# A change to a kernel

A Trainium2 kernel in raw Bass. Each change is traced through the code before it is run; then its result is given, and at the end why.

## The inputs

From the reference program:

~~~python
kernel_name = 'mk_flamingo_gated_d2_seqx_r8_8b016d'
~~~

The reference program's inputs, by name, type and shape:

~~~text
x: float32 [32, 128, 128]
ctx_1024: float32 [32, 77, 128]
g_xattn: float32 [2]
g_ffn: float32 [2]
L0_xattn_Wq: float32 [128, 512]
L0_xattn_Wk: float32 [128, 512]
L0_xattn_Wv: float32 [128, 512]
L0_xattn_Wo: float32 [512, 128]
L0_xattn_bo: float32 [128]
L0_ffn_Wr: float32 [8, 128]
L0_ffn_br: float32 [8]
L0_ffn_Wl1: float32 [8, 128, 512]
L0_ffn_bl1: float32 [8, 512]
L0_ffn_Wl2: float32 [8, 256, 128]
L0_ffn_bl2: float32 [8, 128]
L0_ffn_biases_N: float32 [8]
L1_xattn_Wq: float32 [128, 128]
L1_xattn_bq: float32 [128]
L1_xattn_Wk: float32 [128, 128]
L1_xattn_bk: float32 [128]
L1_xattn_Wv: float32 [128, 128]
L1_xattn_bv: float32 [128]
L1_xattn_Wo: float32 [128, 128]
L1_xattn_bo: float32 [128]
L1_ffn_router_w: float32 [8, 128]
L1_ffn_w1: float32 [8, 128, 256]
L1_ffn_w2: float32 [8, 256, 128]
~~~

## The kernel

This version passes the check below. Parts that the changes do not touch are left out, as marked.

~~~python
from contextlib import ExitStack
import concourse.bass as bass
from concourse import mybir
ALU = mybir.AluOpType
ACT = mybir.ActivationFunctionType
AX = mybir.AxisListType
F32 = mybir.dt.float32
F32R = mybir.dt.float32r
U32 = mybir.dt.uint32
P = 128
EPS = 1e-5
PSUM_BANK = 512
PSUM_BANKS = 8
class Lane:
# ... lines 15 to 17 left out
    def wait(self, *tickets):
        for ticket in tickets:
            if ticket is not None and self.waited.get(ticket[0], 0) < ticket[1]:
                self.waited[ticket[0]] = ticket[1]
                self.steps.append(("wait", *ticket, 0))
    def run(self, emit, *tickets, signal=None, by=1):
        self.wait(*tickets)
        self.steps.append(("do", emit, signal, by))
        if signal is None:
            return None
        self.semaphore(signal)
        self.counts[signal] = self.counts.get(signal, 0) + by
        return signal, self.counts[signal]
    def play(self, eng):
        for kind, what, arg, by in self.steps:
            if kind == "wait":
                eng.wait_ge(self.semaphore(what), arg)
            else:
                ins = what(eng)
                if arg is not None:
                    ins.then_inc(self.semaphore(arg), by)
def flamingo_two_layers(nc, a, out):
    x_dram, ctx_dram = a["x"], a["ctx_1024"]
    NSEQ, SEQ, D = x_dram.shape
    _, NKEY, _ = ctx_dram.shape
    INNER0 = a["L0_xattn_Wq"].shape[1]
    NEXP, _, TWOH0 = a["L0_ffn_Wl1"].shape
    HID1 = a["L1_ffn_w1"].shape[2]
    DK0, DK1 = 64, 8
    NH0, NH1 = INNER0 // DK0, D // DK1
    GS = 4
    NG = NSEQ // GS
    GT = GS * SEQ
    GK = GS * NKEY
    CTX_ROWS = NSEQ * NKEY
    CTX_BLOCKS = (CTX_ROWS + P - 1) // P
    ROW1 = 32
    UH = 8
    assert SEQ == P and D == P and GT == PSUM_BANK and NH0 == UH and NH1 == 2 * UH
    assert TWOH0 == 4 * P and HID1 == 2 * P and NEXP == 8
    with ExitStack() as stack:
        def sbuf(name, shape, dt=F32):
            return stack.enter_context(nc.sbuf_tensor(name, shape, dt))
        semaphores = {}
        def semaphore(name):
            if name not in semaphores:
                semaphores[name] = stack.enter_context(nc.semaphore(name))
# ... lines 65 to 71 left out
        def load(lane, dst, src, name, scattered=False):
            return lane.run(lambda e: e.dma_start(dst, src, allow_slow_non_contiguous=scattered),
                            signal="in_" + name, by=16)
        x_res = sbuf("x_res", [P, NSEQ, D])
        ident = sbuf("ident", [P, P])
        iota8 = sbuf("iota8", [P, NEXP])
# ... lines 78 to 96 stand in the diff
        up_l = sbuf("up_l", [P, NEXP, TWOH0], F32R)
        down = [sbuf("down0", [P, NEXP, 2, D]), sbuf("down1", [P, NEXP, 2, D])]
        up_bias = sbuf("up_bias", [P, NEXP, 4])
        down_bias = sbuf("down_bias", [P, D])
        router = [sbuf(f"router{l}", [P, NEXP]) for l in (0, 1)]
        router_h = [sbuf(f"router{l}_h", [P, NEXP], F32R) for l in (0, 1)]
        router_l = [sbuf(f"router{l}_l", [P, NEXP], F32R) for l in (0, 1)]
        router_b = sbuf("router_b", [P, NEXP])
        select_b = sbuf("select_b", [P, NEXP])
        stats = sbuf("stats", [P, 2, GS, 6])
        mean_var = sbuf("mean_var", [P, 2, GS, 2])
        rstd = sbuf("rstd", [P, 2, GS])
# ... lines 109 to 116 stand in the diff
        prob_t = sbuf("prob_t", [NKEY, 2, UH, SEQ])
        row_max = sbuf("row_max", [P, 2, UH])
        inv_sum = sbuf("inv_sum", [P, 2, NH1])
        o_sb = sbuf("o_sb", [P, 2, INNER0])
        o_t = sbuf("o_t", [P, 2, 4, SEQ])
        scores = sbuf("scores", [P, 2, GS, NEXP])
        ranked = sbuf("ranked", [P, 2, GS, NEXP])
        top_val = sbuf("top_val", [P, 2, GS, 8])
        top_idx = sbuf("top_idx", [P, 2, GS, 8], U32)
        top_idf = sbuf("top_idf", [P, 2, GS, 2])
        hot1 = sbuf("hot1", [P, 2, GS, NEXP])
        hot2 = sbuf("hot2", [P, 2, GS, NEXP])
        hot_d = sbuf("hot_d", [P, 2, GS, NEXP])
        hot_s = sbuf("hot_s", [P, 2, GS, NEXP])
        lead = sbuf("lead", [P, 2, GS])
        lead_w = sbuf("lead_w", [P, 2, GS])
        ew = sbuf("ew", [P, 2, GS, 32])
        ew_t = sbuf("ew_t", [P, 2, P])
# ... lines 135 to 140 stand in the diff
        def split_weight(lane, name, stage, hi, lo, *after):
            th = lane.run(lambda e: e.tensor_copy(hi, stage), *after, signal=name + "_hi")
            return lane.run(lambda e: e.tensor_tensor(lo, stage, hi.bitcast(F32), ALU.subtract), th,
                            signal=name + "_lo")
        raw = [view[:, i, j, :] for view in (acted, hidden) for i in (0, 1) for j in (0, 1)]
# ... lines 146 to 152 stand in the diff
        t_ctx_full = load(act, ctx_stage[:, 0:full_blocks, :],
                          ctx_flat[0:full_blocks * P, :].rearrange("(n p) d -> p n d", p=P), "ctx")
        tail = CTX_ROWS - full_blocks * P
        t_ctx_tail = load(act, ctx_stage[0:tail, full_blocks, :], ctx_flat[full_blocks * P:, :], "ctx_tail")
        raw_w = {}
        t_raw = {}
        for slot, (name, src) in enumerate((("wq0", a["L0_xattn_Wq"]), ("wk0", a["L0_xattn_Wk"]),
                                            ("wv0", a["L0_xattn_Wv"]))):
            raw_w[name] = raw[slot]
            t_raw[name] = load(sync, raw_w[name], src, name)
# ... lines 163 to 169 left out
        for slot, name in ((3, "Wq"), (4, "Wk")):
# ... lines 171 to 173 left out
        t_wv1 = load(sync, wv1[:, :], a["L1_xattn_Wv"], "wv1")
        t_bv1 = load(sync, bv1[:, :], a["L1_xattn_bv"].partition_broadcast(NKEY), "bv1")
# ... lines 176 to 179 left out
        t_mhalf = pool.run(lambda e: e.memset(minus_half[:, :], -0.5), signal="constants")
        t_const = t_mhalf
        for e8 in range(NEXP):
            t_const = pool.run(lambda e, e8=e8: e.memset(iota8[:, e8:e8 + 1], float(e8)), signal="constants")
# ... lines 184 to 198 stand in the diff
                                                          ALU.mult), t_g0, t_bo[l], signal="bo_gated")
                  for l in (0, 1)]
        GEN = (6, 7)
        gen_free = {6: None, 7: None}
        gen_turn = [0]
        def gen_bank():
            n = GEN[gen_turn[0] % 2]
            gen_turn[0] += 1
            return n, gen_free[n]
        t_ctx_t = []
        for first in range(0, CTX_BLOCKS, 4):
            n, free = gen_bank()
            last = min(first + 4, CTX_BLOCKS)
            for j in range(first, last):
                rows = min(P, CTX_ROWS - j * P)
                t = pe.run(lambda e, j=j, rows=rows, n=n, first=first: e.transpose(
                    banks[:, n, (j - first) * P:(j - first) * P + rows], ctx_stage[0:rows, j, :],
# ... lines 216 to 226 stand in the diff
        t_w = {}
        for name, hi, lo, lane in (("wq0", wq_h[0], wq_l[0], pool), ("wk0", wk_h[0], wk_l[0], dve)):
            t_w[name] = split_weight(lane, name, raw_w[name].rearrange("p (a b) -> p a b", a=4),
# ... lines 230 to 243 stand in the diff
        def load_experts(layer, after):
            width = TWOH0 if layer == 0 else HID1
            src_up = a["L0_ffn_Wl1"] if layer == 0 else a["L1_ffn_w1"]
            src_down = a["L0_ffn_Wl2"] if layer == 0 else a["L1_ffn_w2"]
            t_small["down", layer] = load(sync, down[layer][:, :, :, :],
                                          src_down.rearrange("e (t p) d -> p e t d", p=P), f"down{layer}")
            src_router = a["L0_ffn_Wr"] if layer == 0 else a["L1_ffn_router_w"]
            t_r = load(sync, router[layer][:, :], src_router.rearrange("n d -> d n"), f"router{layer}",
                       scattered=True)
            t_small["router", layer] = split_weight(pool, f"router{layer}", router[layer][:, :],
                                                    router_h[layer][:, :], router_l[layer][:, :], t_r)
            if layer == 0:
                load(sync, up_bias[:, :, :], a["L0_ffn_bl1"].rearrange("e (t p) -> p e t", p=P), "moe_bias",
                     scattered=True)
                for i in range(4):
                    load(sync, down_bias[32 * i:32 * i + NEXP, :], a["L0_ffn_bl2"], "moe_bias")
                load(sync, router_b[:, :], a["L0_ffn_br"].partition_broadcast(P), "moe_bias")
                t_small["bias"] = load(sync, select_b[:, :], a["L0_ffn_biases_N"].partition_broadcast(P),
                                       "moe_bias")
            for e8 in range(NEXP):
                slot = e8 % 2
                stage = up_raw[:, slot, 0:width]
                first_after = up_raw_free.get(slot)
                t_in = sync.run(lambda e, stage=stage, e8=e8: e.dma_start(stage, src_up[e8]), first_after,
                                *(after if e8 == 0 else ()), signal=f"in_up_slot{slot}", by=16)
                t_up[layer, e8] = split_weight(pool, "up_split", stage, up_h[:, e8, 0:width],
                                               up_l[:, e8, 0:width], t_in, *(after if e8 == 0 else ()))
                up_raw_free[slot] = t_up[layer, e8]
        x_ready = {b: t_x[b // GS] for b in range(NSEQ)}
        x_read = {b: None for b in range(NSEQ)}
# ... lines 274 to 301 stand in the diff
                                                      ident[:, :]), t_norm, free, t_ident,
                           signal="ln_transposed" if j == GS - 1 else None)
            ln_free[s] = t
            t_h = act.run(lambda e: e.activation(xt_h[:, s, :], banks[:, n, :], ACT.Copy), t, xt_done[s],
                          signal="xt_h")
            t_l = dve.run(lambda e: e.tensor_tensor(xt_l[:, s, :], banks[:, n, :], xt_h[:, s, :].bitcast(F32),
# ... lines 308 to 314 stand in the diff
            pe.run(lambda e: e.matmul(outp, wl, xh, start=False, stop=False))
            return pe.run(lambda e: e.matmul(outp, wh, xl, start=False, stop=True), signal=signal)
        S_BANK = (0, 1)
        PT_BANK = (2, 3)
        O_BANK = (4, 5)
        def attention(layer, state):
# ... lines 321 to 345 stand in the diff
                s = slot_of[g]
                n, free = gen_bank()
# ... lines 348 to 378 stand in the diff
                old = past(pv_done, last_unit(b - 2) if b >= 2 else -1)
                if layer == 0:
                    t = three_pass(banks[0:NKEY, n, :], ctx_th[:, c0:c0 + NKEY], ctx_tl[:, c0:c0 + NKEY],
                                   wv0_h[:, :], wv0_l[:, :], (free, ctx_ready(c0 + NKEY), t_w["wv0"]), "v_proj")
                    t = dve.run(lambda e: e.tensor_copy(
# ... lines 384 to 392 stand in the diff
                gen_free[n] = t
                v_ready[b] = t
# ... lines 395 to 408 stand in the diff
                p_view = prob[:, u % 2, :, :].rearrange("p (k s) n -> p k s n", k=2)
                t = dve.run(lambda e: e.tensor_reduce(m_view, s_view, AX.X, ALU.max), t, signal="row_max")
                t = dve.run(lambda e: e.tensor_tensor(
                    p_view, s_view, m_view.unsqueeze(3).to_broadcast([P, 2, 4, NKEY]), ALU.subtract), t,
                    past(pt_done, u - 2), signal="shifted")
                sub_done[u] = t
                exp_done[u] = act.run(lambda e: e.activation(prob[:, u % 2, :, :], prob[:, u % 2, :, :], ACT.Exp,
                                                             scale=SCALE), t, signal="exp")
            def transpose_prob(u):
                for k in (0, 1):
                    for place in range(4):
                        t = pe.run(lambda e, k=k, place=place: e.transpose(
                            banks[0:NKEY, PT_BANK[k], place * SEQ:(place + 1) * SEQ],
                            prob[:, u % 2, 4 * k + place, :], ident[:, :]),
                            exp_done[u], past(pt_copied, u - 1, k, first=state["pt_free"][k]),
                            signal="prob_transposed" if place == 3 else None)
                    dst = prob_t[:, u % 2, 4 * k:4 * k + 4, :].rearrange("p s n -> p (s n)")
                    if k == 0 or (layer == 1 and u % 2 == 0):
                        pt_copied[u, k] = act.run(lambda e, dst=dst, k=k: e.activation(
                            dst, banks[0:NKEY, PT_BANK[k], :], ACT.Copy), t, past(pv_done, u - 2), signal="prob_t_act")
                    else:
                        pt_copied[u, k] = dve.run(lambda e, dst=dst, k=k: e.tensor_copy(
                            dst, banks[0:NKEY, PT_BANK[k], :]), t, past(pv_done, u - 2), signal="prob_t_dve")
# ... lines 432 to 438 stand in the diff
                    else:
                        dst = banks[:, O_BANK[b % 2], head * DV1:(head + 1) * DV1]
                        old = past(norm_done, b - 2, first=state["o_free"])
# ... lines 442 to 448 stand in the diff
                s = b % 2
# ... lines 450 to 456 stand in the diff
                        past(ot_read, b - 2), signal="o_norm")
                else:
                    o_view = banks[:, O_BANK[s], 0:NH * DV1].rearrange("p (h d) -> p h d", d=DV1)
                    inv = inv_sum[:, s, :]
                    dst = o_sb[:, s, 0:D].rearrange("p (h d) -> p h d", d=DK)
                    t = dve.run(lambda e: e.reciprocal(inv, o_view[:, :, DK]), t, signal="inv_sum")
                    t = dve.run(lambda e: e.tensor_tensor(
                        dst, o_view[:, :, 0:DK], inv.unsqueeze(2).to_broadcast([P, NH, DK]), ALU.mult), t,
                        past(ot_read, b - 2), signal="o_norm")
                norm_done[b] = t
            def transpose_o(b):
                n, free = gen_bank()
# ... lines 469 to 480 left out
            def project_o(b):
                n, free = gen_bank()
                for blk in range(nblk_o):
                    t = pe.run(lambda e, blk=blk: e.matmul(banks[:, n, 0:D], o_t[:, b % 2, blk, :],
                                                           wo[layer][:, blk, :], start=blk == 0,
                                                           stop=blk == nblk_o - 1),
                               ot_ready[b], free, t_wo[layer], signal="y" if blk == nblk_o - 1 else None)
                y_done[b] = t
                t = dve.run(lambda e: e.scalar_tensor_tensor(
                    x_res[:, b, :], banks[:, n, 0:D], gates[:, layer:layer + 1], x_res[:, b, :],
                    ALU.mult, ALU.add), t, x_ready[b], t_g0, signal="x_attn")
                gen_free[n] = t
# ... lines 493 to 501 stand in the diff
                    task()
                    yield
# ... lines 504 to 509 stand in the diff
                        if u % per == 0 and b // GS + 1 < NG:
                            pending = list(prepare(b // GS + 1))
                        score(u)
# ... lines 513 to 515 left out
                    if u < U and half == 0:
                        v_proj(b)
                    if 0 <= u - 1 < U:
                        transpose_prob(u - 1)
# ... lines 520 to 525 stand in the diff
                        project_o(units[u - 4][0])
                    yield
                state["q_free"] = scores_done[U - 1]
                state["s_free"] = sub_done[U - 1]
                state["pt_free"] = (pt_copied[U - 1, 0], pt_copied[U - 1, 1])
                state["o_free"] = norm_done[NSEQ - 1]
# ... lines 532 to 534 left out
        def moe(layer, banks_free):
# ... lines 536 to 542 left out
            slot_of = {}
# ... lines 544 to 546 left out
            def route(g):
                s = slot_of[g]
                n, free = gen_bank()
                for j in range(GS):
                    th, tl = xt_h[:, s, j * P:(j + 1) * P], xt_l[:, s, j * P:(j + 1) * P]
                    t = three_pass(banks[:, n, j * NEXP:(j + 1) * NEXP], th, tl, router_h[layer][:, :],
                                   router_l[layer][:, :], (free, *xt_ready[s], t_small["router", layer]), "router")
                sc, rk = scores[:, s, :, :], ranked[:, s, :, :]
                lg = banks[:, n, 0:GS * NEXP].rearrange("p (j e) -> p j e", e=NEXP)
                old = past(acc_done, g - 2)
                if layer == 0:
                    bias3 = lambda v: v[:, :].unsqueeze(1).to_broadcast([P, GS, NEXP])
                    t = dve.run(lambda e: e.tensor_tensor(sc, lg, bias3(router_b), ALU.add), t, t_small["bias"], old,
                                signal="route")
                    gen_free[n] = t
                    t = dve.run(lambda e: e.tensor_tensor(rk, sc, bias3(select_b), ALU.add), t, signal="route")
                else:
# ... lines 564 to 580 stand in the diff
                t = pool.run(lambda e: e.tensor_tensor(hs, hd, sc, ALU.mult), t, signal="route_pool")
                t = dve.run(lambda e: e.tensor_reduce(lead[:, s, :], hs, AX.X, ALU.add), t, signal="route")
                t = act.run(lambda e: e.activation(lead_w[:, s, :], lead[:, s, :], ACT.Tanh, scale=0.5), t,
                            signal="route_act")
                t = pool.run(lambda e: e.tensor_scalar(lead_w[:, s, :], lead_w[:, s, :], 0.5, 0.5, ALU.mult,
                                                       ALU.add), t, signal="route_pool")
                t = pool.run(lambda e: e.tensor_tensor(
                    hs, hd, lead_w[:, s, :].unsqueeze(2).to_broadcast([P, GS, NEXP]), ALU.mult), t,
                    signal="route_pool")
                t = pool.run(lambda e: e.tensor_tensor(hs, hs, hot2[:, s, :, :], ALU.add), t, signal="route_pool")
                t = pool.run(lambda e: e.tensor_scalar(ew[:, s, :, 0:NEXP], hs, gate, None, ALU.mult), t, old,
                             past(ewt_read, g - 2) if layer == 0 else None, signal="route_pool")
                ew_ready[g] = t
            def down_biases(g):
                s = slot_of[g]
                n, free = gen_bank()
                t = pe.run(lambda e: e.transpose(banks[:, n, 0:P], ew[:, s, :, :].rearrange("p j e -> p (j e)"),
                                                 ident[:, :]), ew_ready[g], free, signal="ew_transposed")
                ewt_read[g] = t
# ... lines 600 to 610 stand in the diff
                    *[x_read[g * GS + j] for j in range(GS)], *[x_ready[g * GS + j] for j in range(GS)],
                    signal="x_down_bias")
                gen_free[m] = t
                for j in range(GS):
                    x_ready[g * GS + j] = t
            def up(g, e8):
                nonlocal up_last_read
                s = slot_of[g]
                h = e8 % 2
                last = g == NG - 1 and False
# ... lines 621 to 651 left out
            def down_proj(g, e8):
# ... lines 653 to 656 left out
                for j in range(GS):
                    for half in (0, 1):
                        t = pe.run(lambda e, j=j, half=half: e.matmul(
# ... lines 660 to 662 left out
                            signal="y_expert" if (j, half) == (GS - 1, 1) else None)
                hidden_read[h] = t
                for j in range(GS):
                    b = g * GS + j
                    x_ready[b] = dve.run(lambda e, j=j, b=b: e.scalar_tensor_tensor(
                        x_res[:, b, :], banks[:, n, j * D:(j + 1) * D], ew[:, s, j, e8:e8 + 1], x_res[:, b, :],
                        ALU.mult, ALU.add), t, ew_ready[g], x_ready[b], x_read[b], signal="x_moe")
                y_free[n] = (x_ready[g * GS + GS - 1],)
                acc_done[g] = x_ready[g * GS + GS - 1]
            def norm(g):
# ... lines 673 to 678 stand in the diff
                for i, (g, e8) in enumerate(order):
                    up(g, e8)
                    if i:
                        down_proj(*order[i - 1])
                        if order[i - 1][1] == NEXP - 1:
# ... lines 684 to 693 stand in the diff
            def finish(g):
                if layer == 0:
                    return
                t_out.append(sync.run(lambda e: e.dma_start(
                    out.rearrange("b p d -> p b d")[:, g * GS:(g + 1) * GS, :], x_res[:, g * GS:(g + 1) * GS, :]),
                    *[x_ready[g * GS + j] for j in range(GS)], signal="out", by=16))
# ... lines 700 to 706 left out
        state = {"q_free": t_ctx_all_transposed, "s_free": None, "pt_free": (None, None), "o_free": None}
        def att(layer):
            drive(attention(layer, state))
            pt = state["pt_free"]
            return (state["s_free"], *pt, state["o_free"])
        load_experts(0, ())
        split_layer1_attention_weights()
        free = att(0)
        m0, m0_free = moe(0, free)
        drive(m0)
        free, up_read = m0_free()
# ... lines 718 to 723 stand in the diff
        sync.wait(t_out[-1])
        block = stack.enter_context(nc.Block())
        @block.sync
# ... lines 727 to 762 left out
~~~

## The check

Each version is built for the chip and then run in the instruction-level simulator with its race detector on. The run must end, and the outputs must be finite and agree with the reference within bounds. A version can fail by a data race, a semaphore race, a deadlock, NaN or inf, wrong values, a read of memory that it has not written, or a refusal by the build. The simulator fills memory that was never written with NaN and refuses most reads of bytes that still belong to an earlier tile. The race detector takes semaphore waits and drains, with what follows from them, as order. Queue order serves between TensorE's matmuls and transposes, except in the row-tile case below; on another engine it does not order a compute instruction's write after an earlier compute instruction's read, whatever the distance. It also counts as data races, when nothing orders them, two engines on one PSUM bank and 32-partition quadrant, reads included; two matmuls from different row tiles of one tiling mode into one bank and quadrant; and two Pool instructions in which different Q7 cores both read or both write the same 16 partitions, the cores being counted from each operand's start partition. A wait on an engine's compute instruction covers its earlier compute instructions. Most reads of SBUF or PSUM bytes last written under another tensor's name are refused, padding included.

## Change 1, to the kernel above

~~~diff
--- before.py
+++ after.py
@@ -78,19 +78,19 @@
         gates_raw = sbuf("gates_raw", [P, 4])
         gates = sbuf("gates", [P, 4])
         minus_half = sbuf("minus_half", [P, GS])
-        ctx_t = sbuf("ctx_t", [P, CTX_ROWS])
         ctx_th = sbuf("ctx_th", [P, CTX_ROWS], F32R)
         ctx_tl = sbuf("ctx_tl", [P, CTX_ROWS], F32R)
-        wq_h = [sbuf(f"wq{l}_h", [P, 4, P], F32R) for l in (0, 1)]
-        wq_l = [sbuf(f"wq{l}_l", [P, 4, P], F32R) for l in (0, 1)]
-        wk_h = [sbuf(f"wk{l}_h", [P, 4, P], F32R) for l in (0, 1)]
-        wk_l = [sbuf(f"wk{l}_l", [P, 4, P], F32R) for l in (0, 1)]
+        BLOCKS = (INNER0 // P, 1)
+        wq_h = [sbuf(f"wq{l}_h", [P, BLOCKS[l], P], F32R) for l in (0, 1)]
+        wq_l = [sbuf(f"wq{l}_l", [P, BLOCKS[l], P], F32R) for l in (0, 1)]
+        wk_h = [sbuf(f"wk{l}_h", [P, BLOCKS[l], P], F32R) for l in (0, 1)]
+        wk_l = [sbuf(f"wk{l}_l", [P, BLOCKS[l], P], F32R) for l in (0, 1)]
         wv0_h = sbuf("wv0_h", [P, INNER0], F32R)
         wv0_l = sbuf("wv0_l", [P, INNER0], F32R)
         wv1 = sbuf("wv1", [P, D])
         wo = [sbuf("wo0", [P, 4, D]), sbuf("wo1", [P, 1, D])]
-        bq1 = sbuf("bq1", [P, 4])
-        bk1 = sbuf("bk1", [P, 4])
+        bq1 = sbuf("bq1", [P, 1])
+        bk1 = sbuf("bk1", [P, 1])
         bv1 = sbuf("bv1", [NKEY, D])
         bo = [sbuf("bo0", [P, D]), sbuf("bo1", [P, D])]
         up_h = sbuf("up_h", [P, NEXP, TWOH0], F32R)
@@ -109,8 +109,6 @@
         x_norm = sbuf("x_norm", [P, 2, GS, D])
         xt_h = sbuf("xt_h", [P, 2, GT], F32R)
         xt_l = sbuf("xt_l", [P, 2, GT], F32R)
-        q_t = sbuf("q_t", [P, 2, 4, GT])
-        k_t = sbuf("k_t", [P, 2, 4, GK])
         v0 = sbuf("v0", [NKEY, 2, NH0, DK0 + 1])
         v1 = sbuf("v1", [NKEY, 2, NH1, DK1 + 1])
         prob = sbuf("prob", [P, 2, UH, NKEY])
@@ -135,6 +133,13 @@
         acted = sbuf("acted", [P, 2, 2, GT])
         hidden = sbuf("hidden", [P, 2, 2, GT])
         up_raw = sbuf("up_raw", [P, 2, TWOH0])
+        layer0_only = ExitStack()
+        q0_t = layer0_only.enter_context(nc.sbuf_tensor("q0_t", [P, 2, 4, GT], F32))
+        k0_diag = layer0_only.enter_context(nc.sbuf_tensor("k0_diag", [P, 2, 4, GS, 2, NKEY], F32))
+        layer0_only.close()
+        q1_t = sbuf("q1_t", [P, 2, 2, GT], F32R)
+        k1_t = sbuf("k1_t", [P, 2, 2, GK], F32R)
+        k1_diag = sbuf("k1_diag", [P, 2, 2, NH1, NKEY], F32R)
         banks = stack.enter_context(nc.psum_tensor("banks", [P, PSUM_BANKS, PSUM_BANK], F32))
         def past(tickets, n, *rest, first=None):
             return first if n < 0 else tickets[(n, *rest) if rest else n]
@@ -146,7 +151,7 @@
         t_ctx = []
         ctx_flat = ctx_dram.rearrange("b k d -> (b k) d")
         full_blocks = CTX_ROWS // P
-        ctx_stage = q_t[:, :, :, :].rearrange("p a b c -> p (a b c)").rearrange("p (n d) -> p n d", d=D)
+        ctx_stage = q0_t[:, :, :, :].rearrange("p a b c -> p (a b c)").rearrange("p (n d) -> p n d", d=D)
         t_x = []
         xg = x_dram.rearrange("b p d -> p b d")
         t_x.append(load(sync, x_res[:, 0:GS, :], xg[:, 0:GS, :], "x0"))
@@ -184,15 +189,9 @@
         for t in (v0[:, :, :, DK0:], v1[:, :, :, DK1:]):
             t_const = pool.run(lambda e, t=t: e.memset(t, 1.0), signal="constants")
         t_const = pool.run(lambda e: e.memset(ew[:, :, :, :], 0.0), signal="constants")
-        t_zero1 = pool.run(lambda e: e.memset(bq1[:, :], 0.0), signal="bias_zero")
-        t_zero1 = pool.run(lambda e: e.memset(bk1[:, :], 0.0), signal="bias_zero")
-        t_bqk1 = []
-        for i in range(4):
-            for name, dst in (("bq", bq1), ("bk", bk1)):
-                src = a[f"L1_xattn_{name}"].rearrange("(b i d) -> i d b", i=4, d=DK1)[i]
-                t_bqk1.append(sync.run(lambda e, dst=dst, i=i, src=src: e.dma_start(
-                    dst[ROW1 * i:ROW1 * i + DK1, :], src, allow_slow_non_contiguous=True), t_zero1, signal="in_bqk1", by=16))
-        t_bqk1 = t_bqk1[-1]
+        load(sync, bq1[:, :], a["L1_xattn_bq"].rearrange("(p o) -> p o", o=1), "bqk1", scattered=True)
+        t_bqk1 = load(sync, bk1[:, :], a["L1_xattn_bk"].rearrange("(p o) -> p o", o=1), "bqk1", scattered=True)
+        t_k0_zero = pool.run(lambda e: e.memset(k0_diag[:, :, :, :, :, :], 0.0), signal="k0_zero")
         t_g0 = act.run(lambda e: e.activation(gates[:, :], gates_raw[:, :], ACT.Tanh), t_gates_x, t_gates_f,
                        signal="gates")
         t_bo_g = [pool.run(lambda e, l=l: e.tensor_scalar(bo[l][:, :], bo[l][:, :], gates[:, l:l + 1], None,
@@ -216,11 +215,13 @@
                     ident[0:rows, 0:rows]), free, t_ident, t_ctx_full, t_ctx_tail,
                     signal="ctx_transposed" if j == last - 1 else None)
             c0, c1 = first * P, min(last * P, CTX_ROWS)
-            t_full = act.run(lambda e, n=n, c0=c0, c1=c1: e.activation(ctx_t[:, c0:c1], banks[:, n, 0:c1 - c0],
-                                                                       ACT.Copy), t, signal="ctx_t")
-            gen_free[n] = t_full
-            t_ctx_t.append(split_weight(dve, "ctx_split", ctx_t[:, c0:c1], ctx_th[:, c0:c1], ctx_tl[:, c0:c1],
-                                        t_full))
+            th = act.run(lambda e, n=n, c0=c0, c1=c1: e.activation(ctx_th[:, c0:c1], banks[:, n, 0:c1 - c0],
+                                                                   ACT.Copy), t, signal="ctx_th")
+            tl = dve.run(lambda e, n=n, c0=c0, c1=c1: e.tensor_tensor(
+                ctx_tl[:, c0:c1], banks[:, n, 0:c1 - c0], ctx_th[:, c0:c1].bitcast(F32), ALU.subtract), th,
+                signal="ctx_tl")
+            gen_free[n] = tl
+            t_ctx_t.append(tl)
         t_ctx_all_transposed = t
         def ctx_ready(row_end):
             return t_ctx_t[min((row_end - 1) // (4 * P), len(t_ctx_t) - 1)]
@@ -230,14 +231,8 @@
                                      hi[:, :, :], lo[:, :, :], t_raw[name])
         t_w["wv0"] = split_weight(dve, "wv0", raw_w["wv0"], wv0_h[:, :], wv0_l[:, :], t_raw["wv0"])
         def split_layer1_attention_weights():
-            for name, hi, lo, slot in (("wq1", wq_h[1], wq_l[1], 5), ("wk1", wk_h[1], wk_l[1], 6)):
-                wide = raw[slot].rearrange("p (b i r) -> p b i r", b=4, i=4)
-                tz = pool.run(lambda e, wide=wide: e.memset(wide, 0.0), signal=name + "_wide")
-                src = raw_w[name].rearrange("p (b i d) -> p b i d", b=4, i=4)
-                tc = pool.run(lambda e, wide=wide, src=src: e.tensor_copy(wide[:, :, :, 0:DK1], src), tz,
-                              t_raw[name], signal=name + "_wide")
-                t_w[name] = split_weight(pool, name, raw[slot].rearrange("p (a b) -> p a b", a=4),
-                                         hi[:, :, :], lo[:, :, :], tc)
+            for name, hi, lo in (("wq1", wq_h[1], wq_l[1]), ("wk1", wk_h[1], wk_l[1])):
+                t_w[name] = split_weight(pool, name, raw_w[name], hi[:, 0, :], lo[:, 0, :], t_raw[name])
         up_raw_free = {}
         t_up = {}
         t_small = {}
@@ -274,28 +269,32 @@
         xt_done = {0: None, 1: None}
         xt_ready = {}
         norm_turn = [0]
-        def layernorm_group(g, keep=None):
+        def layernorm_group(g):
             s = norm_turn[0] % 2
             norm_turn[0] += 1
+            seqs = [g * GS + j for j in range(GS)]
+            for j, b in enumerate(seqs):
+                t_stats = dve.run(lambda e, b=b, j=j: e.bn_stats(stats[:, s, j, :], x_res[:, b, :]), x_ready[b],
+                                  signal="ln_stats")
+            for j in range(GS):
+                t_mv = dve.run(lambda e, j=j: e.bn_aggr(mean_var[:, s, j, :], stats[:, s, j, :]), t_stats,
+                               ln_free[s], signal="ln_mean_var")
+            t_eps = pool.run(lambda e: e.tensor_scalar(rstd[:, s, :], mean_var[:, s, :, 1], EPS, None, ALU.add),
+                             t_mv, ln_free[s], signal="ln_eps")
+            t_rstd = pool.run(lambda e: e.tensor_tensor(rstd[:, s, :], rstd[:, s, :], minus_half[:, :], ALU.pow),
+                              t_eps, t_mhalf, signal="ln_rstd")
+            norm_ready[s] = t_rstd
+            return s
+        def normalize(g, s):
             for j in range(GS):
                 b = g * GS + j
-                t = dve.run(lambda e, b=b, j=j: e.bn_stats(stats[:, s, j, :], x_res[:, b, :]), x_ready[b],
-                            signal="ln_stats")
-            for j in range(GS):
-                t = dve.run(lambda e, j=j: e.bn_aggr(mean_var[:, s, j, :], stats[:, s, j, :]), t, ln_free[s],
-                            signal="ln_mean_var")
-            t_eps = pool.run(lambda e: e.tensor_scalar(rstd[:, s, :], mean_var[:, s, :, 1], EPS, None, ALU.add),
-                             t, ln_free[s], signal="ln_eps")
-            t_rstd = pool.run(lambda e: e.tensor_tensor(rstd[:, s, :], rstd[:, s, :], minus_half[:, :], ALU.pow),
-                              t_eps, t_mhalf, signal="ln_rstd")
-            for j in range(GS):
-                b = g * GS + j
-                t = pool.run(lambda e, b=b, j=j: e.tensor_scalar(
+                t = dve.run(lambda e, b=b, j=j: e.tensor_scalar(
                     x_norm[:, s, j, :], x_res[:, b, :], mean_var[:, s, j, 0:1], rstd[:, s, j:j + 1],
-                    ALU.subtract, ALU.mult), t_rstd, x_ready[b], signal="ln_out")
+                    ALU.subtract, ALU.mult), norm_ready[s], ln_free[s], x_ready[b], signal="ln_out")
                 x_read[b] = t
-            t_norm = t
-            ln_free[s] = t
+            norm_ready[s] = t
+        def transpose_norm(s):
+            t_norm = norm_ready[s]
             n, free = gen_bank()
             for j in range(GS):
                 t = pe.run(lambda e, j=j: e.transpose(banks[:, n, j * P:(j + 1) * P], x_norm[:, s, j, :],
@@ -308,7 +307,7 @@
                                                     ALU.subtract), t_h, xt_done[s], signal="xt_l")
             gen_free[n] = t_l
             xt_ready[s] = (t_h, t_l)
-            return s
+        norm_ready = {}
         ln_free = {0: None, 1: None}
         def three_pass(outp, wh, wl, xh, xl, tickets, signal):
             pe.run(lambda e: e.matmul(outp, wh, xh, start=True, stop=False), *tickets)
@@ -321,25 +320,19 @@
             DK = (DK0, DK1)[layer]
             NH = (NH0, NH1)[layer]
             DV1 = DK + 1
-            ROWT = (DK0, ROW1)[layer]
             HALVES = NH // UH
             v_sb = (v0, v1)[layer]
             SCALE = float(DK) ** -0.5
             nblk_o = (4, 1)[layer]
             def heads(half):
-                for place in range(4):
-                    for k in (0, 1):
-                        if layer == 0:
-                            yield k * 4 + place, 2 * place + k, place, DK0 * k, k, place
-                        else:
-                            i = 2 * half + k
-                            yield k * 4 + place, 4 * place + i, place, ROW1 * i, k, place
+                for slot in range(UH):
+                    yield slot, UH * half + slot, slot // 4, slot % 4
             units = [(b, h) for b in range(NSEQ) for h in range(HALVES)]
             q_ready, k_ready, v_ready = {}, {}, {}
             scores_done = {}
             pv_done, prob_t_read = {}, {}
             sub_done, exp_done, pt_done, pt_copied, norm_done, ot_ready, y_done = {}, {}, {}, {}, {}, {}, {}
-            ot_read = {}
+            ot_read, k1_copied = {}, {}
             last_unit = lambda b: b * HALVES + HALVES - 1
             slot_of = {}
             def q_block(g, blk):
@@ -348,31 +341,52 @@
                 old = past(scores_done, last_unit(g * GS - GS - 1) if g >= 2 else -1, first=state["q_free"])
                 t = three_pass(banks[:, n, :], wq_h[layer][:, blk, :], wq_l[layer][:, blk, :],
                                xt_h[:, s, :], xt_l[:, s, :], (free, *xt_ready[s], t_w[f"wq{layer}"]), "q_proj")
-                if blk == 3:
+                if blk == nblk_o - 1:
                     xt_done[s] = t
                 if layer == 0:
-                    t = act.run(lambda e: e.activation(q_t[:, g % 2, blk, :], banks[:, n, :], ACT.Copy), t, old,
+                    t = act.run(lambda e: e.activation(q0_t[:, g % 2, blk, :], banks[:, n, :], ACT.Copy), t, old,
                                 signal="q_t")
                 else:
-                    t = act.run(lambda e: e.activation(q_t[:, g % 2, blk, :], banks[:, n, :], ACT.Identity,
-                                                       bias=bq1[:, blk:blk + 1]), t, old, t_bqk1, signal="q_t")
+                    t = act.run(lambda e: e.activation(q1_t[:, g % 2, 0, :], banks[:, n, :], ACT.Identity,
+                                                       bias=bq1[:, 0:1]), t, old, t_bqk1, signal="q_t")
+                    t = dve.run(lambda e: e.scalar_tensor_tensor(
+                        q1_t[:, g % 2, 1, :], banks[:, n, :], bq1[:, 0:1], q1_t[:, g % 2, 0, :].bitcast(F32),
+                        ALU.add, ALU.subtract), t, old, t_bqk1, signal="q_tl")
                 gen_free[n] = t
                 q_ready[g] = t
             def k_block(g, blk):
                 c0 = g * GK
                 n, free = gen_bank()
-                old = past(scores_done, last_unit(g * GS - GS - 1) if g >= 2 else -1, first=state["q_free"])
                 t = three_pass(banks[:, n, 0:GK], wk_h[layer][:, blk, :], wk_l[layer][:, blk, :],
                                ctx_th[:, c0:c0 + GK], ctx_tl[:, c0:c0 + GK],
                                (free, ctx_ready(c0 + GK), t_w[f"wk{layer}"]), "k_proj")
                 if layer == 0:
-                    t = act.run(lambda e: e.activation(k_t[:, g % 2, blk, :], banks[:, n, 0:GK], ACT.Copy), t, old,
-                                signal="k_t")
+                    old = past(scores_done, last_unit(g * GS - GS - 1) if g >= 2 else -1, first=t_k0_zero)
+                    for k in (0, 1):
+                        rows = slice(DK0 * k, DK0 * (k + 1))
+                        t = act.run(lambda e, k=k, rows=rows: e.activation(
+                            k0_diag[rows, g % 2, blk, :, k, :],
+                            banks[rows, n, 0:GK].rearrange("p (j n) -> p j n", n=NKEY), ACT.Copy), t if k == 0 else None,
+                            old, signal="k_t")
                 else:
-                    t = act.run(lambda e: e.activation(k_t[:, g % 2, blk, :], banks[:, n, 0:GK], ACT.Identity,
-                                                       bias=bk1[:, blk:blk + 1]), t, old, t_bqk1, signal="k_t")
+                    old = past(k1_copied, g * GS - GS - 1 if g >= 2 else -1, first=state["q_free"])
+                    t = act.run(lambda e: e.activation(k1_t[:, g % 2, 0, :], banks[:, n, 0:GK], ACT.Identity,
+                                                       bias=bk1[:, 0:1]), t, old, t_bqk1, signal="k_t")
+                    t = dve.run(lambda e: e.scalar_tensor_tensor(
+                        k1_t[:, g % 2, 1, :], banks[:, n, 0:GK], bk1[:, 0:1], k1_t[:, g % 2, 0, :].bitcast(F32),
+                        ALU.add, ALU.subtract), t, old, t_bqk1, signal="k_tl")
                 gen_free[n] = t
                 k_ready[g] = t
+            def spread_k(b):
+                g, j = b // GS, b % GS
+                for h in range(NH):
+                    rows = slice(DK1 * h, DK1 * (h + 1))
+                    t = sync.run(lambda e, h=h, rows=rows: e.dma_start(
+                        k1_diag[rows, b % 2, :, h, :].bitcast(F32),
+                        k1_t[rows, g % 2, :, j * NKEY:(j + 1) * NKEY].bitcast(F32)),
+                        k_ready[g], past(scores_done, last_unit(b - 2) if b >= 2 else -1, first=state["k1_zero"]),
+                        signal=f"k1_diag{b % 2}", by=16)
+                k1_copied[b] = t
             def v_proj(b):
                 c0 = b * NKEY
                 n, free = gen_bank()
@@ -384,9 +398,10 @@
                         v0[:, b % 2, :, 0:DK0], banks[0:NKEY, n, :].rearrange("p (h d) -> p h d", d=DK0)),
                         t, old, signal="v")
                 else:
-                    t = pe.run(lambda e: e.matmul(banks[0:NKEY, n, 0:D], ctx_t[:, c0:c0 + NKEY], wv1[:, :],
-                                                  start=True, stop=True), free, ctx_ready(c0 + NKEY), t_wv1,
-                               signal="v_proj")
+                    pe.run(lambda e: e.matmul(banks[0:NKEY, n, 0:D], ctx_th[:, c0:c0 + NKEY].bitcast(F32),
+                                              wv1[:, :], start=True, stop=False), free, ctx_ready(c0 + NKEY), t_wv1)
+                    t = pe.run(lambda e: e.matmul(banks[0:NKEY, n, 0:D], ctx_tl[:, c0:c0 + NKEY].bitcast(F32),
+                                                  wv1[:, :], start=False, stop=True), signal="v_proj")
                     t = dve.run(lambda e: e.tensor_tensor(
                         v1[:, b % 2, :, 0:DK1], banks[0:NKEY, n, 0:D].rearrange("p (h d) -> p h d", d=DK1),
                         bv1[:, :].rearrange("p (h d) -> p h d", d=DK1), ALU.add), t, old, t_bv1, signal="v")
@@ -395,14 +410,24 @@
             def score(u):
                 b, half = units[u]
                 g, j = b // GS, b % GS
-                for slot, head, blk, row, k, place in heads(half):
-                    t = pe.run(lambda e, blk=blk, row=row, k=k, place=place: e.matmul(
-                        banks[:, S_BANK[k], place * NKEY:(place + 1) * NKEY],
-                        q_t[row:row + ROWT, g % 2, blk, j * SEQ:(j + 1) * SEQ],
-                        k_t[row:row + ROWT, g % 2, blk, j * NKEY:(j + 1) * NKEY],
-                        start=True, stop=True, tile_position=(row, 0)),
-                        q_ready[g], k_ready[g], past(sub_done, u - 1, first=state["s_free"]),
-                        signal="scores" if (slot % 4, k) == (3, 1) else None)
+                tok = slice(j * SEQ, (j + 1) * SEQ)
+                free = past(sub_done, u - 1, first=state["s_free"])
+                if layer == 0:
+                    for blk in range(4):
+                        c0 = 2 * (blk % 2) * NKEY
+                        t = pe.run(lambda e, blk=blk, c0=c0: e.matmul(
+                            banks[:, S_BANK[blk // 2], c0:c0 + 2 * NKEY], q0_t[:, g % 2, blk, tok],
+                            k0_diag[:, g % 2, blk, j, :, :].rearrange("p h n -> p (h n)"), start=True, stop=True),
+                            q_ready[g], k_ready[g], free, signal="scores" if blk == 3 else None)
+                else:
+                    passes = [(0, 0, 0), (0, 1, 0), (0, 0, 1), (0, 1, 1), (1, 0, 0), (1, 0, 1)]
+                    for i, (q_part, k_part, k) in enumerate(passes):
+                        h0 = UH * half + 4 * k
+                        t = pe.run(lambda e, q_part=q_part, k_part=k_part, k=k, h0=h0: e.matmul(
+                            banks[:, S_BANK[k], 0:4 * NKEY], q1_t[:, g % 2, q_part, tok],
+                            k1_diag[:, b % 2, k_part, h0:h0 + 4, :].rearrange("p h n -> p (h n)"),
+                            start=(q_part, k_part) == (0, 0), stop=q_part == 1),
+                            q_ready[g], k1_copied[b], free, signal="scores" if i == 5 else None)
                 scores_done[u] = t
                 s_view = banks[:, S_BANK[0]:S_BANK[1] + 1, 0:4 * NKEY].rearrange("p k (s n) -> p k s n", n=NKEY)
                 m_view = row_max[:, u % 2, :].rearrange("p (k s) -> p k s", k=2)
@@ -432,7 +457,7 @@
                 pt_done[u] = t
             def weigh_values(u):
                 b, half = units[u]
-                for slot, head, blk, row, k, place in heads(half):
+                for slot, head, k, place in heads(half):
                     if layer == 0:
                         dst = banks[:, O_BANK[k], place * DV1:(place + 1) * DV1]
                         old = past(norm_done, b - 1, first=state["o_free"])
@@ -442,7 +467,7 @@
                     t = pe.run(lambda e, dst=dst, slot=slot, head=head: e.matmul(
                         dst, prob_t[:, u % 2, slot, :], v_sb[:, b % 2, head, :], start=True, stop=True),
                         pt_copied[u, 0], pt_copied[u, 1], v_ready[b], old,
-                        signal="pv" if (slot % 4, k) == (3, 1) else None)
+                        signal="pv" if slot == UH - 1 else None)
                 pv_done[u] = t
                 if half < HALVES - 1:
                     return
@@ -450,7 +475,7 @@
                 if layer == 0:
                     o_view = banks[:, O_BANK[0]:O_BANK[1] + 1, 0:4 * DV1].rearrange("p k (s d) -> p k s d", d=DV1)
                     inv = inv_sum[:, s, 0:UH].rearrange("p (k s) -> p k s", k=2)
-                    dst = o_sb[:, s, :].rearrange("p (s k d) -> p k s d", k=2, d=DK)
+                    dst = o_sb[:, s, :].rearrange("p (k s d) -> p k s d", k=2, d=DK)
                     t = dve.run(lambda e: e.reciprocal(inv, o_view[:, :, :, DK]), t, signal="inv_sum")
                     t = dve.run(lambda e: e.tensor_tensor(
                         dst, o_view[:, :, :, 0:DK], inv.unsqueeze(3).to_broadcast([P, 2, 4, DK]), ALU.mult), t,
@@ -493,9 +518,13 @@
                 x_ready[b] = t
             def prepare(g):
                 yield lambda: slot_of.__setitem__(g, layernorm_group(g))
-                for blk in range(4):
+                for blk in range(nblk_o):
                     yield lambda blk=blk: k_block(g, blk)
-                for blk in range(4):
+                    if blk == 0:
+                        yield lambda: normalize(g, slot_of[g])
+                    if blk == min(1, nblk_o - 1):
+                        yield lambda: transpose_norm(slot_of[g])
+                for blk in range(nblk_o):
                     yield lambda blk=blk: q_block(g, blk)
             def steps():
                 for task in prepare(0):
@@ -504,6 +533,8 @@
                 per = GS * HALVES
                 U = len(units)
                 pending = []
+                if layer == 1:
+                    spread_k(0)
                 for u in range(U + 4):
                     if u < U:
                         b, half = units[u]
@@ -520,6 +551,8 @@
                     if u < U:
                         for _ in range(-(-len(pending) // left)):
                             pending.pop(0)()
+                        if layer == 1 and half == HALVES - 1 and b + 1 < NSEQ:
+                            spread_k(b + 1)
                     if u - 3 >= 0 and u - 3 < U and units[u - 3][1] == HALVES - 1:
                         transpose_o(units[u - 3][0])
                     if u - 4 >= 0 and units[u - 4][1] == HALVES - 1:
@@ -564,17 +597,20 @@
                     t = dve.run(lambda e: e.tensor_copy(sc, lg), t, old, signal="route")
                     gen_free[n] = t
                     rk = sc
+                t_rk = t
                 for j in range(GS):
-                    t = dve.run(lambda e, j=j: e.max(top_val[:, s, j, :], rk[:, j, :]), t, signal="route")
+                    t = dve.run(lambda e, j=j: e.max(top_val[:, s, j, :], rk[:, j, :]), t_rk, signal="route")
+                t_top = t
                 for j in range(GS):
                     t = dve.run(lambda e, j=j: e.max_index(top_idx[:, s, j, :], top_val[:, s, j, :], rk[:, j, :]),
-                                t, signal="route")
+                                t_top, signal="route")
                 t = dve.run(lambda e: e.tensor_copy(top_idf[:, s, :, :], top_idx[:, s, :, 0:2]), t, signal="route")
                 iota3 = iota8[:, :].unsqueeze(1).to_broadcast([P, GS, NEXP])
+                t_idf = t
                 for k, hot in ((0, hot1), (1, hot2)):
                     t = dve.run(lambda e, k=k, hot=hot: e.tensor_tensor(
                         hot[:, s, :, :], iota3, top_idf[:, s, :, k:k + 1].to_broadcast([P, GS, NEXP]),
-                        ALU.is_equal), t, t_const, signal="route")
+                        ALU.is_equal), t_idf, t_const, signal="route")
                 hd, hs = hot_d[:, s, :, :], hot_s[:, s, :, :]
                 t = pool.run(lambda e: e.tensor_tensor(hd, hot1[:, s, :, :], hot2[:, s, :, :], ALU.subtract), t,
                              signal="route_pool")
@@ -600,11 +636,12 @@
                 t = act.run(lambda e: e.activation(ew_t[:, s, :], banks[:, n, 0:P], ACT.Copy), t, signal="ew_t")
                 gen_free[n] = t
                 m, free = gen_bank()
+                t_ewt = t
                 for j in range(GS):
                     t = pe.run(lambda e, j=j: e.matmul(
                         banks[:, m, j * D:(j + 1) * D], ew_t[32 * j:32 * j + NEXP, s, :],
                         down_bias[32 * j:32 * j + NEXP, :], start=True, stop=True, tile_position=(32 * j, 0)),
-                        t, free, t_small["bias"], signal="down_bias")
+                        t_ewt, free, t_small["bias"], signal="down_bias")
                 xv = x_res[:, g * GS:(g + 1) * GS, :]
                 t = dve.run(lambda e: e.tensor_tensor(
                     xv, banks[:, m, :].rearrange("p (j d) -> p j d", d=D), xv, ALU.add), t,
@@ -673,6 +710,8 @@
                 slot_of[g] = layernorm_group(g)
             def steps():
                 norm(0)
+                normalize(0, slot_of[0])
+                transpose_norm(slot_of[0])
                 route(0)
                 yield
                 order = [(g, e8) for g in range(NG) for e8 in range(NEXP)]
@@ -684,10 +723,15 @@
                             finish(order[i - 1][0])
                     if e8 == 1 and layer == 0:
                         down_biases(g)
-                    if e8 == 3 and g + 1 < NG:
-                        norm(g + 1)
-                    if e8 == 5 and g + 1 < NG:
-                        route(g + 1)
+                    if g + 1 < NG:
+                        if e8 == 2:
+                            norm(g + 1)
+                        elif e8 == 3:
+                            normalize(g + 1, slot_of[g + 1])
+                        elif e8 == 4:
+                            transpose_norm(slot_of[g + 1])
+                        elif e8 == 5:
+                            route(g + 1)
                     yield
                 down_proj(*order[-1])
                 finish(NG - 1)
@@ -718,6 +762,8 @@
         pe.wait(*free)
         state.update(s_free=None, pt_free=(None, None), o_free=None)
         load_experts(1, (up_read,))
+        state["k1_zero"] = pool.run(lambda e: e.memset(k1_diag[:, :, :, :, :].bitcast(F32), 0.0), state["q_free"],
+                                    signal="k1_zero")
         free = att(1)
         m1, m1_free = moe(1, free)
         drive(m1)
~~~

### Trace

1. Hunks in order.
- Buffers: `ctx_t` is dropped. Layer-1 `wq/wk` shrink to one block; `bq1`, `bk1` become `[P,1]`.
- `q_t`, `k_t` are replaced by `q0_t`, `k0_diag` (closed early), then `q1_t`, `k1_t`, `k1_diag` over the same bytes. `ctx_stage` moves to `q0_t`.
- Bias loads become two DMAs on `in_bqk1`; a `k0_diag` memset is added.
- Context split reads PSUM directly (ACT, then DVE). The layer-1 weight split loses its wide form.
- Layernorm is cut into `layernorm_group`, `normalize` (now DVE) and `transpose_norm`.
- `q_block`, `k_block`, `v_proj` and `score` are rewritten and `spread_k` is added; head order changes in `weigh_values` and `o_norm`.
- `prepare` and `steps` get new places. `route` waits on `t_rk`, `t_top`, `t_idf`.
- `down_biases` waits on `t_ewt`. The MoE norm is spread over e8 = 2, 3, 4. The `k1_zero` memset is added.

2. Aliased bytes. `q0_t` is 2·4·512·4 = 16 KiB per partition. `q1_t` is 8 KiB, `k1_t` 64·NKEY bytes, `k1_diag` 256·NKEY bytes. Could layer 1 write while layer 0 still reads? ACT writes of `q1_t` and `k1_t` for g < 2 wait `state["q_free"]`, which is `scores_done[U - 1]` of layer 0, a PE ticket covering every earlier score. The memset of `k1_diag` waits the same. `ctx_stage` in `q0_t`: the first `q0_t` write waits `t_ctx_all_transposed`; `t` there is still the last transpose, since the new lines assign `th` and `tl`. Each new name is written before reading where it is read: `k1_diag` whole by memset, then DMAs.

3. `k0_diag`. Pool zeroes it; ACT writes of rows 0:64 with k=0 and 64:128 with k=1 wait `t_k0_zero` for g = 0, 1. For g = 2 the wait is `scores_done[last_unit(3)]`, the last use of slot 0. The second ACT write passes None for `t`, yet the same ACT lane has already waited on the projection. The off-diagonal blocks stay zero. Input and output start on the same partitions.

4. Scores, layer 0. Block blk holds heads 2blk and 2blk+1; columns go to bank blk//2 at 2(blk%2)·NKEY, so blk=3 lands in bank 1, slots 6 and 7. `heads` yields slot = head, and `o_norm` stores `(k s d)`, head = 4k+s. The orders agree. All are full K=128 matmuls, so no row tiles meet here. Two start=True groups in one bank use disjoint columns, and each is single, so a cleared bit costs nothing.

5. Scores, layer 1. Passes (0,0),(0,1),(1,0) per bank: start only on the first, stop on the last. Bank 0 gets i = 0, 1, 4 and bank 1 gets i = 2, 3, 5. Clearing bits in one bank does not touch the other. The dropped low×low term is the one `three_pass` also drops.

6. `spread_k`. Sixteen DMAs add 16 each to `k1_diag{b%2}`. For b=0 the target is 256; b=2 issues only after `scores_done[last_unit(0)]`, whose matmul waited on 256. So no increment of b=2 can meet the wait for b=0. `spread_k(4)` comes after the last unit of b=3, where the pending tasks have been popped (the line defining `left` is left out), so `k_ready[1]` should exist. `k1_t` for g=2 waits `k1_copied[3]`. The row slices 8h:8h+8 lie in dim 0 on both sides. On the sync queue these DMAs follow the expert loads, whose waits are on Pool splits queued ahead of `k1_zero`; no cycle shows. Whether the builder objects to F32R operands written under a bitcast is something the Trainium skill does not say; the casts look deliberate, and a small refusal risk stays.

7. Layernorm. `bn_aggr` tickets use `t_stats`, the last stats, covering four. `mean_var[s]` is overwritten only after `ln_free[s]`, the PE transpose, which had waited on DVE `normalize`. `bn_stats` rewriting `stats[s]` two turns later follows a DVE wait on `t_rstd`, which covers the old `bn_aggr`. `x_norm` writes wait `ln_free[s]`. In `project_o` the write of `x_res` has no `x_read` wait, but `y` descends from scores, q, transpose and normalize of that group, so it is ordered.

8. Layer-1 weight source. `raw[3]` and `raw[4]` lie in `acted` and `hidden`; the MoE overwrites them. Pool split them before its `ln_rstd` for moe 0, and `up` needs the normalized group, so the Pool ticket orders this.

9. Context split and v. DVE reads bank n after waiting `th`, so ACT and DVE do not overlap there, and `gen_free[n] = tl` covers both. The layer-1 v sum is high plus low times `wv1`, K=128 in both passes, accumulating in one bank. In `q_block` and `k_block` the DVE residual likewise waits the ACT copy.

10. `route`. Four `e.max` write distinct `top_val` rows; `t_top` is the last ticket and covers the earlier ones. `hot1` and `hot2` are distinct buffers, and Pool waits on the second. No access loses an order it needs.

11. `down_biases`. The old loop passed `t`, rebound each trip, so matmul j+1 waited for the completion of matmul j. The new loop passes `t_ewt, free, t_small["bias"]` on every trip. At j=0 those waits are emitted; at j=1, 2, 3 `Lane.wait` finds the same tickets already waited and emits none. So four matmuls run back to back:
- j=0: rows 0:8, tile (0,0), bank m columns 0:128;
- j=1: rows 32:40, tile (32,0), columns 128:256;
- j=2 and j=3: tiles (64,0) and (96,0), columns 256:384 and 384:512.
All write partitions 0–127 of bank m, hence all four quadrants. Is anything else ordering them? Queue order serves between TensorE instructions except across row tiles, and these are different row tiles of one mode. The Trainium skill's PSUM page reports that such writes into one bank and quadrant raise the collision error, disjoint columns being no help. The `down_bias` increments remain, but only DVE waits, on the last one. This is unordered on every schedule, first at g=0, e8=1 of moe 0.

12. Weighing. The certain fault is the removed chain in `down_biases`: row tiles (0,0) and (32,0) writing PSUM bank m with no wait. The other rewritten accesses closed on printed waits; only a builder objection to the F32R bitcasts could come sooner. The forecast is a data race reported between the down-bias matmuls in layer 0's MoE.

Verdict before the run: it fails with a data race (chance of passing: 5 in 100).

### Result

The version failed with a data race.

~~~text
PsumBankConflict: PSUM bank conflict (core 0): PE WRITE(banks) and the earlier PE WRITE(banks) both use PSUM bank 6, partitions 0-31, and nothing orders them: the earlier instruction is PE instruction #1286 and engine PE is only synchronized with PE instructions through #1285. PSUM collision: two Tensor Engine matmuls from different row tiles (stationary operands at SBUF partitions 0 and 32, tiling mode 32x128) write the same PSUM bank quadrant (partitions 0-127 and 0-127) without ordering. The PE array runs different row tiles of one tiling mode concurrently; on trn2 this is NRT error 1004 (PSUM_COLLISION) at 4 or more fp32 columns per matmul and silently wrong sums at 1-2 columns.
Prior Instruction I-2366 :  PE Matmult wait:S[in_moe_bias]>=112 out=[dt.float32@banks_set+3072:[[4096, 128], [1, 128]]] in=[dt.float32@down_bias_set:[[128, 8], [1, 128]], dt.float32@ew_t_set:[[256, 8], [1, 128]]] start_tensor_calc=True stop_tensor_calc=True tile_size=(32, 128) tile_position=(0, 0)  update:S[down_bias]++1
Current Instruction I-2367 :  PE Matmult out=[dt.float32@banks_set+3200:[[4096, 128], [1, 128]]] in=[dt.float32@down_bias_set+4096:[[128, 8], [1, 128]], dt.float32@ew_t_set+8192:[[256, 8], [1, 128]]] start_tensor_calc=True stop_tensor_calc=True tile_size=(32, 128) tile_position=(32, 0)  update:S[down_bias]++1
~~~

## Trying a fix

Step 11 found it: instructions I-2366 and I-2367 are the j=0 and j=1 `down_bias` matmuls, row tiles 0 and 32, both writing bank 6. Passing `t_ewt` on every trip removed the wait between them; the loop must pass the rebound `t` again.

~~~diff
--- before.py
+++ after.py
@@ -637,10 +637,9 @@
                 gen_free[n] = t
                 m, free = gen_bank()
-                t_ewt = t
                 for j in range(GS):
                     t = pe.run(lambda e, j=j: e.matmul(
                         banks[:, m, j * D:(j + 1) * D], ew_t[32 * j:32 * j + NEXP, s, :],
                         down_bias[32 * j:32 * j + NEXP, :], start=True, stop=True, tile_position=(32 * j, 0)),
-                        t_ewt, free, t_small["bias"], signal="down_bias")
+                        t, free, t_small["bias"], signal="down_bias")
                 xv = x_res[:, g * GS:(g + 1) * GS, :]
                 t = dve.run(lambda e: e.tensor_tensor(
~~~

At j=0 `t` is still the ACT ticket of `ew_t`; afterwards it is the previous matmul's `down_bias` ticket, so each row tile starts after the one before has completed. Each wait counts an increment queued earlier on the same engine, so no cycle arises. No space is added. The remaining risk is a fault hidden until now in layer 1, in `spread_k`, the aliased buffers or the F32R casts; the printed waits there appear to close. Chance of passing: 90 in 100.

The patched version passed the check.

The run confirms that the restored chain removes the conflict and that no other fault was hidden behind it in the simulator; the patched version was not run on a chip. It cures the fault by taking that hunk back whole; the rest of change 1 stays. No other printed matmul of the changed version sets `tile_position`. "Each wait counts an increment queued earlier on the same engine" is false at j=0, whose `t` is an ACT ticket. No run here tested each of the other hunks alone.

## Why change 1 failed

The rule that decides is in the check text: TensorE queue order does not serve across row tiles of one tiling mode that write one bank and quadrant; disjoint columns do not help. Before the change the rebound `t` supplied the missing order. A chip would be harmed too: the Trainium skill's PSUM page reports error 1004 at 4 or more fp32 columns per matmul, and each matmul here writes 128.

The trace in hindsight. The verdict before the run was right, and step 11 decided it: it found that j=1 to 3 emit no wait, and named the row tiles and the shared bank. Step 6's doubt about a refusal of the F32R bitcasts is settled: the build gave a program, and the patched version, which keeps those lines, passed. Step 6 also leaned on the left-out line defining `left`, and step 8 on the left-out load of `raw[3]`, `raw[4]` and the left-out body of `up`; the pass agrees with both for the simulator. So step 12 said too much when it had all the other accesses close on printed waits. Step 6 also named only Pool splits as the waits of the expert loads: in layer 1 the load at `e8 == 0` waits for `up_read` as well, and the pass shows no cycle there either. The trace named no second fault, and none showed.

To carry over. When a change removes a wait between TensorE matmuls, for instance by replacing a rebound ticket by a fixed one in a loop, check whether they use different row tiles of one tiling mode into one PSUM bank and quadrant, since queue order does not cover that pair and disjoint columns do not help.
